# A change to a kernel

A Trainium2 kernel in raw Bass. Each change is traced through the code before it is run; then its result is given, and at the end why.

## The inputs

From the reference program:

~~~python
kernel_name = 'mk_gnn_preln_d1_gnn_r8_69c336'
_drawn_inputs = setup_inputs
def setup_inputs(seed: int=0):
    np.random.seed(seed)
    _w = jnp.asarray
    def _rec_inputs():
        import jax
        import jax.numpy as jnp
        _gk = jax.random.key(seed)
        x = -0.0003713 + 1 * jax.random.normal(jax.random.fold_in(_gk, 1), (12500, 128), jnp.float32)
        _s = jax.random.randint(jax.random.fold_in(_gk, 2), (100000,), 0, 12500, jnp.int32)
        _d = jax.random.randint(jax.random.fold_in(_gk, 3), (100000,), 0, 12500, jnp.int32)
        _loop = jnp.arange(12500, dtype=jnp.int32)
        src = jnp.concatenate([_s, _d, _loop])
        dst = jnp.concatenate([_d, _s, _loop])
        _o = jnp.argsort(dst, stable=True)
        src = src[_o]
        dst = dst[_o]
        return (x, src, dst)
    x, src, dst = _rec_inputs()
    def _L0_gnn_setup():
        import jax, jax.numpy as jnp
        import numpy as np
        N = 12500
        E = 100000
        IN = 128
        OUT = 128
        def layer_norm(x, g, b, eps=1e-05):
            m = x.mean(-1, keepdims=True)
            v = jnp.mean((x - m) ** 2, axis=-1, keepdims=True)
            return (x - m) * jax.lax.rsqrt(v + eps) * g + b
        key = jax.random.key(seed)
        ks = jax.random.split(key, 8)
        s = 1.0 / np.sqrt(IN)
        x = jax.random.normal(ks[0], (N, IN), jnp.float32)
        edge_index = jax.random.randint(ks[1], (2, E), 0, N)
        batch = jnp.zeros((N,), jnp.int32)
        W1a = jax.random.normal(ks[2], (IN, IN), jnp.float32) * s
        W1b = jax.random.normal(ks[3], (IN, IN), jnp.float32) * s
        ln1_g = jnp.ones((IN,), jnp.float32)
        ln1_b = jnp.zeros((IN,), jnp.float32)
        ln2_g = jnp.ones((IN,), jnp.float32)
        ln2_b = jnp.zeros((IN,), jnp.float32)
        w = jnp.ones((IN,), jnp.float32)
        W2a = jax.random.normal(ks[4], (IN, 2 * IN), jnp.float32) * (1.0 / np.sqrt(2 * IN))
        W2b = jax.random.normal(ks[5], (OUT, IN), jnp.float32) * s
        return {'x': x, 'edge_index': edge_index, 'batch': batch, 'W1a': W1a, 'W1b': W1b, 'ln1_g': ln1_g, 'ln1_b': ln1_b, 'w': w, 'ln2_g': ln2_g, 'ln2_b': ln2_b, 'W2a': W2a, 'W2b': W2b}
    _L0_gnn_all = _L0_gnn_setup()
    _L0_gnn_in = {k: v for k, v in _L0_gnn_all.items() if k in ('W1a', 'W1b', 'ln1_g', 'ln1_b', 'w', 'ln2_g', 'ln2_b', 'W2a', 'W2b')}
    del _L0_gnn_all
    return {'x': x, 'src': src, 'dst': dst, 'L0_gnn_W1a': _L0_gnn_in['W1a'], 'L0_gnn_W1b': _L0_gnn_in['W1b'], 'L0_gnn_ln1_g': _L0_gnn_in['ln1_g'], 'L0_gnn_ln1_b': _L0_gnn_in['ln1_b'], 'L0_gnn_w': _L0_gnn_in['w'], 'L0_gnn_ln2_g': _L0_gnn_in['ln2_g'], 'L0_gnn_ln2_b': _L0_gnn_in['ln2_b'], 'L0_gnn_W2a': _L0_gnn_in['W2a'], 'L0_gnn_W2b': _L0_gnn_in['W2b']}
def setup_inputs(seed=0):
    import zlib
    import numpy as np
    out = dict(_drawn_inputs(seed))
    spreads = {'L0_gnn_ln1_g': (1.0, 0.2),
     'L0_gnn_ln1_b': (0.0, 0.1),
     'L0_gnn_w': (1.0, 0.2),
     'L0_gnn_ln2_g': (1.0, 0.2),
     'L0_gnn_ln2_b': (0.0, 0.1)}
    factors = {}
    for name, (base, spread) in spreads.items():
        noise = np.random.default_rng([zlib.crc32(name.encode()), seed]).standard_normal(out[name].shape)
        drawn = base * np.exp(spread * noise) if base else spread * noise
        out[name] = jnp.asarray(drawn.astype(out[name].dtype))
    for name, factor in factors.items():
        out[name] = (out[name] * factor).astype(out[name].dtype)
    return out
~~~

## The kernel

This version passes the check below. Parts that the changes do not touch are left out, as marked.

~~~python
import math
from contextlib import ExitStack
import concourse.bass as bass
from concourse import mybir
F32 = mybir.dt.float32
BF16 = mybir.dt.bfloat16
F16 = mybir.dt.float16
I32 = mybir.dt.int32
ALU = mybir.AluOpType
ACT = mybir.ActivationFunctionType
AX = mybir.AxisListType
ds = bass.ds
P = 128
EPS = 1e-5
BATCH = 7
DN = 14
DWIN = 12
DCOL = 128
STRIDE = 136
CH = 6
NCH = 6
NPRE = 6
RAWS = 71
WIN = 64
PER = DN + CH * NCH
TICKS = CH * NCH
HALF = TICKS // 2
WIDTH = 704
ROW = 386
def gnn_kernel(nc, x, src, dst, W1a, W1b, ln1_g, ln1_b, w, ln2_g, ln2_b, W2a, W2b, out):
    N, D = x.shape
    E, = src.shape
    NT = -(-N // P)
# ... lines 34 to 37 left out
    NB = NT // BATCH
    FULL = E // P
    TAIL = E - FULL * P
    PRE = NPRE * CH
    NP = (ET - PRE) // PER
    REST = ET - PRE - NP * PER
    NM = NPRE + NP * NCH
    NS = NM + -(-REST // CH)
# ... lines 46 to 56 stand in the diff
        if s < NM:
            return PRE + (s - NPRE) // NCH * PER + DN + (s - NPRE) % NCH * CH
        return PRE + NP * PER + (s - NM) * CH
    def chunk_tiles(s):
# ... lines 61 to 63 left out
    def begins(r):
        return PRE + TICKS * r
    def raw_of(s, k):
        g, last = divmod(s - NPRE, NCH // 2)
        return g if last == NCH // 2 - 1 and k == CH - 1 and 0 <= g < NRAW else None
    def raw_tile(g):
        return PRE + g // 2 * PER + DN + CH * (NCH // 2) * (g % 2 + 1) - 1
    fills, filled = {}, {}
    for s in range(NS):
        for k in range(chunk_tiles(s)):
            if raw_of(s, k) is None:
                fills[s % 4, k] = fills.get((s % 4, k), 0) + 1
# ... lines 76 to 85 left out
    done = [0] + [settled(PRE + r * PER) for r in range(1, NP + 1)]
    origin = [t * P for t in done]
    added, order = {}, 1
    for s in range(NS):
# ... lines 90 to 96 left out
    for r in range(NP - 1):
        fresh = range(done[r], done[r + 1])
        assert len(fresh) <= 4, (r, len(fresh))
        for i, t in enumerate(fresh):
            start[t] = begins(r + 1) + 5 + i * (9 if len(fresh) > 2 else 14)
    T_LAST = begins(NP)
    free = [start[t] + 15 for t in range(done[NP - 1] - 2, done[NP - 1])]
    free = dict(zip((done[NP - 1] % 2, 1 - done[NP - 1] % 2), free)) | {2: T_LAST, 3: T_LAST}
    after = {}
    for t in range(done[NP - 1], NT):
        after[t] = T_LAST + 5
        if t >= done[NP]:
            s = next((s for s in range(NM, NS) if settled(chunk_first(s) + chunk_tiles(s)) > t), NS - 1)
# ... lines 110 to 114 left out
    before = [None] * NT
    for t in range(NT):
        turn[t] = lane[:t + 1].count(lane[t])
        before[t] = max((i for i in range(t) if lane[i] == lane[t]), default=None)
        assert before[t] is None or start[t] >= start[before[t]] + 15
        assert t == 0 or start[t] > start[t - 1]
    def nodes_at(p):
        return [(t, p - start[t]) for t in range(NT) if 0 <= p - start[t] < 16]
    def sums_after(t):
        r = next((r for r in range(NP) if done[r + 1] > t), NP)
        if r < NP:
            return added["dense", r], r % 2, origin[r]
# ... lines 127 to 147 stand in the diff
        end = (b + 1) * BATCH * ROW // 2 - (NT * ROW // 2 - NT * D)
        return min(NB - 3, (end - 1) // (BATCH * D)) + 1 if end > 0 else 0
    def combine_tick(r):
        return begins(r + 1)
    table = nc.dram_tensor("messages", [NPAD, D], F32, kind="Internal").ap()
    with ExitStack() as ctx:
        def sb(name, shape, dt=F32):
            return ctx.enter_context(nc.sbuf_tensor(name, shape, dt))
        def sem(name):
            return ctx.enter_context(nc.semaphore(name))
        def part(whole, at, *shape):
            size = 1
            for n in shape:
                size *= n
            a = whole[:, at:at + size]
            names = "abc"[:len(shape)]
            return a.rearrange(f"p ({' '.join(names)}) -> p {' '.join(names)}", **dict(zip(names, shape)))
        TAB = NT * ROW // 2
        XOFF = TAB - NT * D
        mem = sb("mem", [P, TAB + NRAW * D])
        parts = mem[:, 0:TAB].bitcast(BF16).rearrange("p (t c) -> p t c", c=ROW)
        x_flat = mem[:, XOFF:TAB]
        x_all = part(mem, XOFF, NT, D)
# ... lines 171 to 187 stand in the diff
        xn, hn, hT, z1, aT, z2, fT, hid, res = (lane_buffers(i) for i in range(9))
        src_raw = part(gh, 0, EB, P).bitcast(I32)
        src_f = part(gh, EB * P, EB, P)
        dst_raw = part(nodes, 0, EB, P).bitcast(I32)
        dst_f = part(nodes, EB * P, EB, P)
        w_nat = part(nodes, 2 * EB * P, 5, P)
# ... lines 194 to 206 stand in the diff
        key = sb("key", [P, EB * P])
        key_low = idx[:, :].bitcast(F32)
        idx_dense = idx[:, PRE:PRE + NP * PER].rearrange("p (r k) -> p r k", k=PER)[:, :, 0:DN]
        low_dense = key_low[:, PRE:PRE + NP * PER].rearrange("p (r k) -> p r k", k=PER)[:, :, 0:DN]
        off_i = sb("off_i", [1, ND], I32)
        base_i = sb("base_i", [1, NP + NS], I32)
# ... lines 213 to 220 left out
        iota_r = sb("iota_r", [P, NT * DWIN], F16)
# ... lines 222 to 231 left out
        st1 = sb("st1", [P, 2, BATCH, 6])
        mean2, apart, spread, apart2, var1, sd1 = (
            sb(n, [P, 2, BATCH]) for n in ("mean2", "apart", "spread", "apart2", "var1", "sd1"))
# ... lines 235 to 246 left out
        d_sum = sb("d_sum", [DCOL, 2 * D])
        spot = sb("spot", [DCOL, P])
        drow = e_h[0:1, :].bitcast(I32)
        gT = e_hT
        ps = ctx.enter_context(nc.psum_tensor("ps", [P, 8, 512], F32))
        flat = ps[:, :, :].rearrange("p b c -> p (b c)")
        psT = [flat[:, 0:BATCH * P], flat[:, 1024:1024 + BATCH * P]]
        psR = [flat[:, 2048:2048 + BATCH * P], flat[:, 3072:3072 + BATCH * P]]
# ... lines 255 to 261 stand in the diff
        pEh, pEr, pD, pDc = (ps[:, 7, i * P:(i + 1) * P] for i in range(4))
        pDD = ps[:, 7, 2 * P:4 * P].rearrange("p (k n) -> p k n", k=2)
        src_pad, dst_pad, x_pad = sem("src_pad"), sem("dst_pad"), sem("x_pad")
        src_in, dst_in = sem("src_in"), sem("dst_in")
        w_in, vec_in = sem("w_in"), sem("vec_in")
        ident_zero, consts, iota_set, iota_cast = sem("ident_zero"), sem("consts"), sem("iota_set"), sem("iota_cast")
        src_cast, dst_cast = sem("src_cast"), sem("dst_cast")
# ... lines 269 to 275 stand in the diff
        acc_zero = sem("acc_zero")
        x_in = [sem("x_in0"), sem("x_in1")]
        m_stats, m_joined, m_var, m_std, m_rstd, m_norm = (sem(n) for n in ("m_stats", "m_joined", "m_var", "m_std", "m_rstd", "m_norm"))
        m_h, m_hT, m_hTs, m_r, m_relu = (sem(n) for n in ("m_h", "m_hT", "m_hTs", "m_r", "m_relu"))
        r_out = [sem("r_out0"), sem("r_out1")]
        c_high, c_rest, c_mid, c_low = (sem(n) for n in ("c_high", "c_rest", "c_mid", "c_low"))
        r_set, built, taken, applied = sem("r_set"), sem("built"), sem("taken"), sem("applied")
        d_summed, spot_set, d_turned = sem("d_summed"), sem("spot_set"), sem("d_turned")
        got = [[sem(f"got{q}_{k}") for k in range(CH)] for q in range(4)]
        gathers_begun = sem("gathers_begun")
        hot_made, hot_ready, chunk_used = sem("hot_made"), sem("hot_ready"), sem("chunk_used")
        sums_set = sem("sums_set")
        xn_in = [sem(f"xn_in{i}") for i in range(4)]
        first_in, x_src_in = sem("first_in"), sem("x_src_in")
        e_var, e_std, e_rstd, e_norm, e_hs, e_turned, e_copied, e_made, e_msg = (
            sem(n) for n in ("e_var", "e_std", "e_rstd", "e_norm", "e_hs", "e_turned", "e_copied", "e_made", "e_msg"))
        u_h, u_hT, u_hTs = sem("u_h"), sem("u_hT"), sem("u_hTs")
        u_sums = sem("u_sums")
        u_raw, u_small, u_var, u_std, u_scale, u_z1, u_z1T, u_aT, u_y = (
            sem(n) for n in ("u_raw", "u_small", "u_var", "u_std", "u_scale", "u_z1", "u_z1T", "u_aT", "u_y"))
        u_var2, u_std2, u_scale2, u_z2, u_z2T, u_fT, u_hid, u_hids, u_o, u_res = (
            sem(n) for n in ("u_var2", "u_std2", "u_scale2", "u_z2", "u_z2T", "u_fT", "u_hid", "u_hids", "u_o", "u_res"))
        res_out = [sem(f"res_out{i}") for i in range(4)]
        g_idx, g_row, g_got, g_turned, g_copied, g_sum = (
            sem(n) for n in ("g_idx", "g_row", "g_got", "g_turned", "g_copied", "g_sum"))
# ... lines 301 to 303 left out
        block = ctx.enter_context(nc.Block())
        @block.sync
        def _(sp):
            a, step = raw_tile(0), raw_tile(1) - raw_tile(0)
            for i in range(2):
                sp.dma_start(idx_first[:, i, :],
                             src[PRE * P:(PRE + NR0 // 2 * PER) * P].rearrange("(r k p) -> p r k", k=PER, p=P)[:, :, a - PRE + i * step],
                             allow_slow_non_contiguous=True).then_inc(first_in, 16)
            def load_edges(a, raw, pad, came):
                full = (EB - 1) * P
                sp.dma_start(raw[:, 0:EB - 1, :],
                             a[0:full * P].rearrange("(b p e) -> p b e", p=P, e=P)).then_inc(came, 16)
                sp.wait_ge(pad, 1)
                sp.dma_start(raw[0:FULL - full, EB - 1, :],
                             a[full * P:FULL * P].rearrange("(p e) -> p e", e=P)).then_inc(came, 16)
                sp.dma_start(raw[FULL - full:FULL - full + 1, EB - 1, 0:TAIL],
                             a[FULL * P:E].rearrange("(p e) -> p e", p=1)).then_inc(came, 16)
            def load_x(i, q):
                if not (isinstance(i, int) and i == 0):
                    sp.wait_ge(x_in[q], 16 * i)
                sp.dma_start(x_all[:, ds((2 * i + q) * BATCH, BATCH), :], x[ds((2 * i + q) * BATCH * P, BATCH * P), :]
                             .rearrange("(t p) d -> p t d", p=P)).then_inc(x_in[q], 16)
            def store_batch(i, q, last=False):
                b = 2 * i + q
                sp.wait_ge(m_relu, b + 1)
                rows = rb[:, q, :].rearrange("p (t d) -> p t d", d=D) if last else x_all[:, ds(b * BATCH, BATCH), :]
                sp.dma_start(table[ds(b * BATCH * P, BATCH * P), :].rearrange("(t p) d -> p t d", p=P),
# ... lines 331 to 333 left out
            for k, m in enumerate(weights):
                sp.dma_start(w_nat[:, k, :], m).then_inc(w_in, 16)
# ... lines 336 to 339 left out
            for k, v in enumerate(vectors):
                sp.dma_start(vec[:, k:k + 1], v.rearrange("(p o) -> p o", o=1)).then_inc(vec_in, 16)
            AHEAD = 4
            with sp.Fori(2, AHEAD) as i:
                for q in range(2):
                    load_x(i, q)
            with sp.Fori(0, NB // 2 - AHEAD - 1) as i:
# ... lines 347 to 353 left out
            sp.wait_ge(x_in[1], 16 * (NB // 2 - 1))
            sp.wait_ge(x_pad, 1)
            sp.dma_start(x_all[:, NT - BATCH:NT - 1, :], x[(NT - BATCH) * P:(NT - 1) * P, :]
                         .rearrange("(t p) d -> p t d", p=P)).then_inc(x_in[1], 16)
            sp.dma_start(x_all[0:LAST, NT - 1, :], x[(NT - 1) * P:N, :]).then_inc(x_in[1], 16)
            with sp.Fori(NB // 2 - AHEAD, NB // 2 - 1) as i:
                for q in range(2):
                    store_batch(i, q)
            for q in range(2):
                store_batch(NB // 2 - 1, q, last=True)
            def load_tile(t, q, last=False):
                rows = LAST if last else P
                sp.dma_start(xn[q][0:rows, :], x[ds(t * P, rows), :]).then_inc(xn_in[q], 16)
            def store_tile(t, q, last=False):
                rows = LAST if last else P
                sp.wait_ge(u_res, t + 1)
                sp.dma_start(out[ds(t * P, rows), :], res[q][0:rows, :]).then_inc(res_out[q], 16)
            sp.wait_ge(flag_set, 1)
            flag = sp.value_load(flag_i[0:1, 0:1], min_val=0, max_val=1)
            with sp.If(flag == 0):
                load_tile(0, 0)
                load_tile(1, 1)
# ... lines 376 to 382 stand in the diff
                    store_tile(t, lane[t], last=t == NT - 1)
                    for i in range(t + 1, NT):
                        if before[i] == t:
                            load_tile(i, lane[i], last=i == NT - 1)
                for q in range(4):
                    sp.wait_ge(res_out[q], 16 * lane.count(q))
            with sp.Else():
                sp.dma_start(drow[:, :], dst[0:P].rearrange("(o e) -> o e", o=1)).then_inc(g_row, 16)
                with sp.Fori(1, FULL) as j:
                    sp.wait_ge(g_sum, j)
                    sp.dma_start(drow[:, :], dst[ds(j * P, P)].rearrange("(o e) -> o e", o=1)).then_inc(g_row, 16)
                sp.wait_ge(g_sum, FULL)
                sp.dma_start(drow[:, 0:TAIL], dst[FULL * P:E].rearrange("(o e) -> o e", o=1)).then_inc(g_row, 16)
                load_tile(0, 0)
                load_tile(1, 1)
                with sp.Fori(0, NT // 2 - 2) as i:
# ... lines 399 to 404 left out
                load_tile(NT - 1, 1, last=True)
                store_tile(NT - 2, 0)
                store_tile(NT - 1, 1, last=True)
                for q in range(2):
                    sp.wait_ge(res_out[q], 16 * (NT // 2))
        @block.gpsimd
        def _(pool):
# ... lines 412 to 416 left out
            nc.gpsimd.iota(iota_f, pattern=[[1, NT * DWIN]], base=0, channel_multiplier=0,
# ... lines 418 to 422 left out
            for g in range(NRAW):
                if g == NR0:
                    pool.wait_ge(idx_set, 1)
                index = idx_first[:, g % 2, g // 2:g // 2 + 1] if g < NR0 else idx[:, raw_tile(g):raw_tile(g) + 1]
                nc.gpsimd.indirect_dma_start(
# ... lines 428 to 434 stand in the diff
            flag = pool.value_load(flag_i[0:1, 0:1], min_val=0, max_val=1)
            def gather(s, k, index):
                return nc.gpsimd.indirect_dma_start(
                    out=gat[:, s % 4, k * D:(k + 1) * D], out_offset=None, in_=table,
                    in_offset=bass.IndirectOffsetOnAxis(ap=index, axis=0))
            with pool.If(flag == 0):
                for s in range(NS):
                    if s >= 4:
                        pool.wait_ge(chunk_used, s - 3)
                    for k in range(chunk_tiles(s)):
                        if raw_of(s, k) is None:
                            at = chunk_first(s) + k
                            gather(s, k, idx[:, at:at + 1]).then_inc(got[s % 4][k], 16)
# ... lines 448 to 457 left out
        @block.tensor
        def _(pe):
            pe.wait_ge(consts, 3)
            pe.wait_ge(src_cast, 1)
            def turn_edges(f, turned):
                for b in range(EB):
                    last = nc.tensor.transpose(flat[:, b * P:(b + 1) * P], f[:, b, :], ident[:, :])
                last.then_inc(turned, 1)
            turn_edges(src_f, src_turned)
            pe.wait_ge(w_in, 16 * len(weights))
            for k in range(len(weights)):
                last = nc.tensor.transpose(flat[:, 2048 + k * P:2048 + (k + 1) * P], w_nat[:, k, :], ident[:, :])
            last.then_inc(w_turned, 1)
            pe.wait_ge(idx_set, 1)
            pe.wait_ge(w_set, 1)
            def turn_h(i, q):
# ... lines 474 to 477 left out
                for k in range(BATCH):
                    last = nc.tensor.transpose(psT[q][:, k * P:(k + 1) * P], hb[:, q, k, :], ident[:, :])
                last.then_inc(m_hT, 1)
            def multiply_h(i, q):
# ... lines 482 to 485 left out
                for k in range(BATCH):
                    last = nc.tensor.matmul(psR[q][:, k * P:(k + 1) * P], hTb[:, q, k * P:(k + 1) * P], W1aT,
                                            start=True, stop=True)
                last.then_inc(m_r, 1)
# ... lines 490 to 500 left out
            by_period = key[0:1, PRE:PRE + NP * PER].rearrange("p (r k) -> p r k", k=PER)
            nc.tensor.matmul(ps[:, 6, 0:ND], ones[0:1, :], by_period[:, :, 0:DN], start=True, stop=True)
            nc.tensor.matmul(ps[:, 5, 0:NP * NCH], ones[0:1, :], by_period[:, :, DN:PER:CH], start=True, stop=True)
            nc.tensor.matmul(ps[:, 4, 0:NPRE], ones[0:1, :], key[0:1, 0:PRE:CH], start=True, stop=True)
            nc.tensor.matmul(ps[:, 4, NPRE:NPRE + NS - NM], ones[0:1, :], key[0:1, PRE + NP * PER:ET:CH],
                             start=True, stop=True).then_inc(base_sent, 1)
            pe.wait_ge(bad_set, 1)
            nc.tensor.matmul(ps[0:1, 7, 0:1], ones[:, 0:1], bad[:, 8:9], start=True, stop=True).then_inc(bad_summed, 1)
# ... lines 509 to 549 left out
            def add_tile(s, k):
# ... lines 551 to 554 left out
                n = chunk_tiles(s)
                last = nc.tensor.matmul(psS[s % 2], gat[:, s % 4, k * D:(k + 1) * D], hot[:, s % 4, k, :],
                                        start=k == 0, stop=k == n - 1)
                if k == n - 1:
# ... lines 559 to 583 stand in the diff
                pe.wait_ge(spot_set, r + 1)
                pe.wait_ge(e_msg, min(2 * r + 2, NRAW))
                nc.tensor.matmul(pD, d_sum[:, 0:D], spot[:, :], start=True, stop=True)
                nc.tensor.matmul(pDc, d_sum[:, D:2 * D], spot[:, :], start=True, stop=True).then_inc(d_turned, 1)
            flag = pe.value_load(flag_i[0:1, 0:1], min_val=0, max_val=1)
            with pe.If(flag == 0):
                for p in range(TICKS_ALL):
# ... lines 591 to 595 left out
                    for t, o in nodes_at(p):
                        q = lane[t]
                        if o == 0:
                            if q > 1:
                                pe.wait_ge(taken, NBUILD)
                            turn_node_h(t, q, before[t])
                        if o == 1:
                            count, side, first = sums_after(t)
                            pe.wait_ge(sums_set, count)
                            at = t * P - first
                            sums(t, q, acc[:, side, at:at + P], cnt[:, side, at:at + P])
# ... lines 607 to 614 left out
                        if o == 13:
                            project(t, q)
                    g, o = divmod(p - PRE, HALF)
                    if 0 <= g < NRAW and o == 6:
# ... lines 619 to 626 stand in the diff
                    for r in range(NP):
                        if p == combine_tick(r) + 2:
                            place(r)
            with pe.Else():
                def turn_tile(j, first):
# ... lines 632 to 634 left out
                    nc.tensor.transpose(ps[:, 0, 0:P], gat[:, 0, 0:P], ident[:, :]).then_inc(g_turned, 1)
# ... lines 636 to 649 left out
        @block.scalar
        def _(act):
# ... lines 652 to 656 left out
            def normalise(i, q):
# ... lines 658 to 661 left out
                for k in range(BATCH):
                    t = b * BATCH + k
                    last = nc.scalar.activation(hb[:, q, k, :], x_flat[:, ds(t * D, D)], ACT.Relu,
                                                scale=rs_all[:, ds(t, 1)], bias=nm_all[:, ds(t, 1)])
                last.then_inc(m_h, 1)
            def relu(i, q, last=False):
                b = 2 * i + q
                act.wait_ge(m_r, b + 1)
                if last:
                    act.wait_ge(iota_cast, 1)
                rows = rb[:, q, :] if last else x_flat[:, ds(b * BATCH * D, BATCH * D)]
# ... lines 673 to 693 left out
            relu(i, 0, last=True)
            relu(i, 1, last=True)
            def messages(b):
                rows = rb[:, b % 2, :] if b >= NB - 2 else x_flat[:, b * BATCH * D:(b + 1) * BATCH * D]
                return rows.rearrange("p (t d) -> p t d", d=D)
            def part_of(b, k):
                return parts[:, b * BATCH:(b + 1) * BATCH, k * D:(k + 1) * D]
            def high_part(b):
                if covered(b):
                    act.wait_ge(c_low, covered(b))
                nc.scalar.copy(part_of(b, 0), messages(b)).then_inc(c_high, 1)
            def mid_part(b):
                act.wait_ge(c_rest, b + 1)
                nc.scalar.copy(part_of(b, 1), messages(b)).then_inc(c_mid, 1)
            def columns_of(batch):
                return nc.values_load_multi_w_load_instructions(
                    off_i[0:1, batch * DN:(batch + 1) * DN], engines=[mybir.EngineType.Activation],
                    min_val=0, max_val=STRIDE - DWIN, skip_runtime_bounds_check_because="the flag says that they are in range")[1]
# ... lines 712 to 725 stand in the diff
            def node_h(t, q, n):
                act.wait_ge(xn_in[q], 16 * n)
                nc.scalar.activation(hn[q], xn[q], ACT.Relu, scale=rs_all[:, ds(t, 1)],
                                     bias=nm_all[:, ds(t, 1)]).then_inc(u_h, 1)
            def keep_node_h(t, q, n):
                act.wait_ge(u_hT, t + 1)
                nc.scalar.copy(hT[q], pT[q]).then_inc(u_hTs, 1)
# ... lines 733 to 756 left out
            def raw_keep(g):
                act.wait_ge(e_turned, g + 1)
                nc.scalar.copy(e_hT[:, :], pEh).then_inc(e_copied, 1)
# ... lines 760 to 768 left out
            with act.If(flag == 0):
                for q in range(2):
                    act.wait_ge(r_out[q], 16 * (NB // 2))
                high_part(0)
                for p in range(TICKS_ALL):
# ... lines 774 to 780 stand in the diff
                        if o == 0:
                            keep_node_h(*at)
                        if o == 2:
                            std_sum(*at)
                        if o == 5:
                            scale_agg(*at)
                        if o == 7:
                            std_mix(*at)
                        if o == 10:
                            scale_fx(*at)
                        if o == 12:
                            relu_hidden(*at)
                    g, o = divmod(p - PRE, HALF)
# ... lines 794 to 800 left out
                        raw_relu(g)
                    if p in convert_at:
                        b = convert_at[p]
                        behind = b + 1 < NB and covered(b + 1) <= b
# ... lines 805 to 815 stand in the diff
                        act.wait_ge(c_low, NB)
            with act.Else():
                act.wait_ge(g_sum, ET)
                def one_node(t, q, n):
# ... lines 820 to 824 left out
        @block.vector
        def _(dve):
# ... lines 827 to 841 left out
            nc.vector.tensor_copy(iota_r[:, :], iota_f[:, :]).then_inc(iota_cast, 1)
            def base_at(s):
                return ND + (s - NPRE if NPRE <= s < NM else NP * NCH + (s if s < NPRE else NPRE + s - NM))
            def find_keys():
# ... lines 846 to 850 left out
                nc.vector.tensor_copy(base_b[:, 0:ND], ps[:, 6, 0:ND])
                nc.vector.tensor_copy(base_b[:, ND:ND + NP * NCH], ps[:, 5, 0:NP * NCH])
                nc.vector.tensor_copy(base_b[:, ND + NP * NCH:ND + NS], ps[:, 4, 0:NPRE + NS - NM]).then_inc(prep, 1)
                dve.wait_ge(prep, 2)
                by_period = key[:, PRE:PRE + NP * PER].rearrange("p (r k) -> p r k", k=PER)
                dense_b = base_b[:, 0:ND].rearrange("p (r j) -> p r j", j=DN)
                chunk_b = base_b[:, ND:ND + NP * NCH].rearrange("p (r c) -> p r c", c=NCH)
                nc.vector.tensor_tensor(off_b, dense_b, dense_b[:, :, 0:1].broadcast_to([P, NP, DN]),
                                        ALU.subtract).then_inc(prep, 1)
                dve.wait_ge(dst_set, 1)
                nc.vector.tensor_tensor(by_period[:, :, 0:DN], by_period[:, :, 0:DN], dense_b, ALU.subtract)
                for c in range(NCH):
                    a = DN + c * CH
                    nc.vector.tensor_tensor(by_period[:, :, a:a + CH], by_period[:, :, a:a + CH],
                                            chunk_b[:, :, c:c + 1].broadcast_to([P, NP, CH]), ALU.subtract)
                for s in (*range(NPRE), *range(NM, NS)):
                    tiles, at = key[:, chunk_first(s):chunk_first(s) + chunk_tiles(s)], base_at(s)
                    nc.vector.tensor_scalar(tiles, tiles, base_b[:, at:at + 1], None, ALU.subtract)
                nc.vector.tensor_tensor(rel[:, 0:ND].rearrange("p (r j) -> p r j", j=DN), dense_b[0:1, :, :],
                                        shift_o[:, 0:NP].unsqueeze(2).broadcast_to([1, NP, DN]), ALU.subtract)
                nc.vector.tensor_tensor(rel[:, ND:ND + NP * NCH].rearrange("p (r c) -> p r c", c=NCH), chunk_b[0:1, :, :],
                                        shift_o[:, 0:NP].unsqueeze(2).broadcast_to([1, NP, NCH]), ALU.subtract)
                nc.vector.tensor_copy(rel[:, ND + NP * NCH:ND + NP * NCH + NPRE],
                                      base_b[0:1, ND + NP * NCH:ND + NP * NCH + NPRE])
                nc.vector.tensor_scalar(rel[:, ND + NP * NCH + NPRE:ND + NS], base_b[0:1, ND + NP * NCH + NPRE:ND + NS],
# ... lines 876 to 878 left out
                nc.vector.tensor_tensor(off_b, off_b, iota_n[:, 0:DN].unsqueeze(1).broadcast_to([P, NP, DN]),
                                        ALU.add).then_inc(prep, 1)
                nc.vector.tensor_copy(base_i[:, 0:NP], rel[:, 0:ND].rearrange("p (r j) -> p r j", j=DN)[:, :, 0])
                nc.vector.tensor_copy(base_i[:, NP:NP + NS], rel[:, ND:ND + NS])
                first_tiles, last_tiles = key[:, 0:PRE], key[:, PRE + NP * PER:ET]
                nc.vector.tensor_reduce(bad[:, 0:1], by_period[:, :, DN:PER], AX.XY, ALU.max)
                nc.vector.tensor_reduce(bad[:, 1:2], last_tiles, AX.X, ALU.max)
                nc.vector.tensor_reduce(bad[:, 10:11], first_tiles, AX.X, ALU.max)
                nc.vector.tensor_reduce(bad[:, 2:3], by_period[:, :, 0:DN], AX.XY, ALU.max)
                nc.vector.tensor_reduce(bad[0:1, 3:4], rel[:, ND:ND + NS], AX.X, ALU.max)
                nc.vector.tensor_reduce(bad[0:1, 5:6], rel[:, 0:ND], AX.X, ALU.max)
                nc.vector.tensor_reduce(bad[:, 6:7], key[:, 0:ET], AX.X, ALU.min)
                nc.vector.tensor_reduce(bad[0:1, 7:8], rel[:, 0:ND + NS], AX.X, ALU.min)
                dve.wait_ge(prep, 5)
                nc.vector.tensor_copy(off_i[:, :].rearrange("p (r j) -> p r j", j=DN), off_b[0:1, :, :])
                nc.vector.tensor_reduce(bad[0:1, 4:5], off_b[0:1, :, DN - 1], AX.X, ALU.max)
                nc.vector.tensor_tensor(past[:, :, 1:DN], off_b[:, :, 1:DN], off_b[:, :, 0:DN - 1], ALU.subtract)
                nc.vector.tensor_tensor(past[:, :, 0], off_b[:, :, DN - 1], by_period[:, :, DN - 1], ALU.add).then_inc(prep, 1)
                dve.wait_ge(prep, 6)
                nc.vector.scalar_tensor_tensor(out=by_period[:, :, 0:DN], in0=parted, scalar=float(DWIN),
                                               in1=by_period[:, :, 0:DN], op0=ALU.mult, op1=ALU.add)
                nc.vector.tensor_reduce(bad[:, 9:10], past[:, :, 1:DN], AX.XY, ALU.min)
                nc.vector.tensor_reduce(bad[:, 11:12], past[:, :, 1:DN], AX.XY, ALU.max)
                nc.vector.tensor_reduce(bad[:, 12:13], past[:, :, 0], AX.X, ALU.max).then_inc(prep, 1)
# ... lines 903 to 915 left out
                nc.vector.tensor_scalar(flag_i[:, :], ps[0:1, 7, 0:1], 1.0, None, ALU.min).then_inc(flag_set, 1)
            def find_places():
                nc.vector.tensor_scalar(past, off_b, iota_p[:, 0:1], None, ALU.is_le).then_inc(pos_made, 1)
                dve.wait_ge(pos_made, 1)
                nc.vector.tensor_scalar(off_b[:, :, 0], off_b[:, :, DN - 1], float(DWIN), iota_p[:, 0:1],
                                        ALU.add, ALU.is_le).then_inc(pos_made, 1)
                nc.vector.tensor_reduce(pos[:, :], past, AX.X, ALU.add).then_inc(pos_made, 1)
                dve.wait_ge(pos_made, 3)
                nc.vector.scalar_tensor_tensor(out=pos[:, :], in0=off_b[:, :, 0], scalar=float(2 * P), in1=pos[:, :],
                                               op0=ALU.mult, op1=ALU.subtract).then_inc(pos_made, 1)
                dve.wait_ge(pos_made, 4)
                nc.vector.tensor_scalar(pos[:, :], pos[:, :], iota_p[:, 0:1], 1.0, ALU.add, ALU.add).then_inc(pos_made, 1)
# ... lines 928 to 939 left out
            def spreads(i, q, extra=0):
                b = 2 * i + q
                dve.wait_ge(x_in[q], 16 * (i + 1) + extra)
                for k in range(BATCH):
                    last = nc.vector.bn_stats(st1[:, q, k, :], x_flat[:, ds((b * BATCH + k) * D, D)])
                last.then_inc(m_stats, 1)
# ... lines 946 to 956 left out
            def scales(i, q):
                b = 2 * i + q
                dve.wait_ge(m_std, b + 1)
                nc.vector.reciprocal(rs_all[:, ds(b * BATCH, BATCH)], sd1[:, q, :]).then_inc(m_rstd, 1)
                dve.wait_ge(m_rstd, b + 1)
                nc.vector.scalar_tensor_tensor(out=nm_all[:, ds(b * BATCH, BATCH)], in0=mean2[:, q, :], scalar=-0.5,
                                               in1=rs_all[:, ds(b * BATCH, BATCH)],
# ... lines 964 to 993 left out
            def messages(b):
                rows = rb[:, b % 2, :] if b >= NB - 2 else x_flat[:, b * BATCH * D:(b + 1) * BATCH * D]
                return rows.rearrange("p (t d) -> p t d", d=D)
            def part_of(b, k):
                return parts[:, b * BATCH:(b + 1) * BATCH, k * D:(k + 1) * D]
# ... lines 999 to 1001 left out
            def low_part(b):
                dve.wait_ge(c_mid, b + 1)
                nc.vector.tensor_tensor(part_of(b, 2), messages(b), part_of(b, 1), ALU.subtract)
                nc.vector.memset(parts[:, b * BATCH:(b + 1) * BATCH, 3 * D:3 * D + 1], 1.0).then_inc(c_low, 1)
# ... lines 1006 to 1018 stand in the diff
                if s >= 4:
                    dve.wait_ge(chunk_used, s - 3)
                nc.vector.tensor_tensor(hot[:, s % 4, 0:n, :], win.unsqueeze(1).broadcast_to([P, n, WIN]),
# ... lines 1022 to 1027 left out
            def add_chunk(s):
                side, count, at = chunk_period(s) % 2, added["chunk", s], NP + base_at(s) - ND
                at = dve.value_load(base_i[0:1, at:at + 1], min_val=0, max_val=WIDTH - WIN)
                dve.wait_ge(chunk_used, s + 1)
                dve.wait_ge(sums_set, count - 1)
# ... lines 1033 to 1039 stand in the diff
                if r == 0:
                    dve.wait_ge(pos_made, 5)
                nc.vector.tensor_scalar(spot[:, :], iota_n[:, :], pos[:, r:r + 1], None,
                                        ALU.is_equal).then_inc(spot_set, 1)
            def add_dense(r):
                side, count = r % 2, added["dense", r]
                at = dve.value_load(base_i[0:1, r:r + 1], min_val=0, max_val=WIDTH - P)
                dve.wait_ge(d_turned, r + 1)
                dve.wait_ge(sums_set, count - 1)
                nc.vector.tensor_tensor(both[:, side, :, ds(at, P)], both[:, side, :, ds(at, P)], pDD,
# ... lines 1050 to 1109 left out
            with dve.If(flag == 0):
                for s in range(2):
                    ready_hot(s)
                    ready_counts(s)
# ... lines 1114 to 1119 stand in the diff
                        if p % CH == 0 and 0 < p // CH < NS:
                            add_chunk(p // CH - 1)
                        if p == END:
                            add_chunk(NS - 1)
# ... lines 1124 to 1131 left out
                        for t, o in nodes_at(p):
                            at = t, lane[t], turn[t]
                            if o == 2:
                                agg_stats(*at)
                            if o == 3:
                                agg_norm(*at)
                            if o == 7:
                                mix_stats(*at)
                            if o == 8:
                                mix_norm(*at)
                            if o == 14:
                                residual(*at)
                        g, o = divmod(p - PRE, HALF)
# ... lines 1145 to 1147 left out
                            raw_scale(g)
                        if p % CH == 1 and p // CH + 2 < NS:
                            ready_hot(p // CH + 2)
                        if p % CH == 2 and p // CH + 2 < NS:
# ... lines 1152 to 1160 stand in the diff
                        if b and covered(b) < b:
                            low_part(b - 1)
                        if b + 1 == NB or covered(b + 1) > b:
                            low_part(b)
            with dve.Else():
# ... lines 1166 to 1169 left out
                def add_edges(j, n):
                    dve.wait_ge(g_row, 16 * (j + 1))
                    dve.wait_ge(g_turned, j + 1)
                    nc.vector.tensor_copy(gT[:, :], ps[:, 0, 0:P]).then_inc(g_copied, 1)
                    dve.drain()
                    with dve.Fori(0, n) as e:
                        at = dve.value_load(drow[0:1, ds(e, 1)], min_val=0, max_val=N - 1)
                        nc.vector.tensor_tensor(acc_full[:, ds(at, 1)], acc_full[:, ds(at, 1)], gT[:, ds(e, 1)], ALU.add)
                        nc.vector.tensor_tensor(cnt_full[:, ds(at, 1)], cnt_full[:, ds(at, 1)], ones[0:1, 0:1], ALU.add)
                        dve.drain()
                    dve.drain().then_inc(g_sum, 1)
                with dve.Fori(0, FULL) as j:
                    nc.vector.tensor_copy(idx_now[:, 0:1], idx[:, ds(j, 1)]).then_inc(g_idx, 1)
# ... lines 1183 to 1210 left out
~~~

## The check

Each version is built for the chip and then run in the instruction-level simulator with its race detector on. The run must end, and the outputs must be finite and agree with the reference within bounds. A version can fail by a data race, a semaphore race, a deadlock, NaN or inf, wrong values, a read of memory that it has not written, or a refusal by the build. The simulator fills memory that was never written with NaN and refuses most reads of bytes that still belong to an earlier tile.

## Change 1, to the kernel above

~~~diff
--- before.py
+++ after.py
@@ -46,11 +46,11 @@
     ND = NP * DN
     NRAW = min(RAWS, 2 * NP)
     NR0 = 10
-    HI = (NT + NT // 2 % 2 + 1) // 2 // 2 * 2
-    HIS = ((0, HI), (HI, NT))
+    HI = -(-NT // 3)
+    HIS = ((0, HI), (HI, 2 * HI), (2 * HI, NT))
     END = PRE + NP * TICKS + REST
     assert D == P and NT % BATCH == 0 and NB % 2 == 0 and 0 < REST and TAIL and EB * P >= ET
-    assert all((b - a) % 2 == 0 and (b - a) // 2 * DWIN <= 512 for a, b in HIS)
+    assert HI * DWIN <= 512
     def chunk_first(s):
         if s < NPRE:
             return s * CH
@@ -127,21 +127,18 @@
         s = next((s for s in range(NM, NS) if settled(chunk_first(s) + chunk_tiles(s)) > t), NS - 1)
         return added["chunk", s], NP % 2, origin[NP]
     def build_of(b):
-        return b // (2 * DN), b // DN % 2, b % DN
-    NBUILD = 2 * DN * NP
-    build_tick = {b: (PRE - 1) * b // DN for b in range(DN)}
-    for b in range(DN, NBUILD):
-        half, j = b // DN - 1, b % DN
-        build_tick[b] = PRE + HALF * half + 1 + int(1.2 * j)
-    build_at = {p: b for b, p in build_tick.items()}
+        return b // (3 * DN), b // DN % 3, b % DN
+    NBUILD = 3 * DN * NP
+    build_at = {}
+    for b in range(NBUILD):
+        r, h, j = build_of(b)
+        p = begins(r - 1) + 14 + TICKS // 3 * h + TICKS // 3 * j // DN
+        build_at[p] = build_at.get(p, []) + [b]
     def applies_at(p):
         r, o = (p - PRE) // TICKS, (p - PRE) % TICKS
-        if 0 <= r < NP and 2 <= o < HALF:
-            i, n = o - 2, HALF - 2
-            return r, range(HI * i // n, HI * (i + 1) // n)
-        if 0 <= r < NP and o >= HALF:
-            i, n = o - HALF, HALF
-            return r, range(HI + (NT - HI) * i // n, HI + (NT - HI) * (i + 1) // n)
+        if 0 <= r < NP and o >= 2:
+            i, n = o - 2, TICKS - 2
+            return r, range(NT * i // n, NT * (i + 1) // n)
         return r, range(0)
     convert_at = {(PRE - 1) * b // NB: b for b in range(NB)}
     def covered(b):
@@ -171,17 +168,18 @@
         x_src = part(mem, TAB, NRAW, D)
         acc_full = mem[:, 0:NPAD]
         cnt_full = mem[0:1, NPAD:2 * NPAD]
-        blocks = sb("blocks", [P, HI * STRIDE])
-        A = blocks[:, :].bitcast(BF16).rearrange("p (h i c) -> p h i c", h=2, c=STRIDE)
+        blocks = sb("blocks", [P, NT * STRIDE // 2])
+        A = blocks[:, :].bitcast(BF16).rearrange("p (i c) -> p i c", c=STRIDE)
         gh = sb("gh", [P, 4 * CH * (D + WIN)])
         gat = part(gh, 0, 4, CH * D)
         hot = part(gh, 4 * CH * D, 4, CH, WIN)
         nodes = sb("nodes", [P, 4 * WIDTH + 18 * D])
         both = nodes[:, 0:4 * WIDTH].rearrange("p (s k n) -> p s k n", s=2, k=2)
         acc, cnt = both[:, :, 0, :], both[0:1, :, 1, :]
-        ones_hot = sb("ones_hot", [P, HI * DWIN + DN * P // 2])
-        R = ones_hot[:, 0:HI * DWIN].bitcast(BF16).rearrange("p (q c) -> p q c", q=2)
-        low = ones_hot[:, HI * DWIN:HI * DWIN + DN * P // 2].bitcast(BF16).rearrange("p (j c) -> p j c", j=DN)
+        RW = 3 * HI * DWIN // 2
+        ones_hot = sb("ones_hot", [P, RW + DN * P // 2])
+        R = ones_hot[:, 0:RW].bitcast(BF16).rearrange("p (q c) -> p q c", q=3)
+        low = ones_hot[:, RW:RW + DN * P // 2].bitcast(BF16).rearrange("p (j c) -> p j c", j=DN)
         def lane_buffers(i):
             return [part(nodes, 4 * WIDTH + (2 * i + q) * D, D) for q in range(2)] + \
                 [part(blocks, (2 * i + q) * D, D) for q in range(2)]
@@ -194,13 +192,13 @@
         base_b = nodes[:, 2 * EB * P + 5 * P:2 * EB * P + 5 * P + ND + NS]
         hb = part(blocks, 0, 2, BATCH, D)
         hTb = part(blocks, 2 * BATCH * D, 2, BATCH * P)
-        RB = HI * STRIDE - 2 * BATCH * D
+        RB = NT * STRIDE // 2 - 2 * BATCH * D
         rb = part(blocks, RB, 2, BATCH * D)
         iota_f = blocks[:, RB:RB + NT * DWIN]
         parted = part(blocks, 4 * BATCH * D, NP, DN).bitcast(I32)
         off_b = part(blocks, 4 * BATCH * D + ND, NP, DN)
-        past = part(blocks, 4 * BATCH * D + 2 * ND, NP, DN)
-        assert 4 * BATCH * D + 3 * ND <= RB
+        past = part(ones_hot, ND + NS + 1, NP, DN)
+        assert 4 * BATCH * D + 2 * ND <= RB and 2 * ND + NS + 1 <= RW + DN * P // 2
         rel = ones_hot[0:1, 0:ND + NS]
         hot_sum = sb("hot_sum", [P, 4, WIN])
         idx = sb("idx", [P, EB * P], I32)
@@ -255,7 +253,7 @@
         psS = [ps[:, q, 0:WIN] for q in range(2)]
         psC = [ps[:, q, WIN:2 * WIN] for q in range(2)]
         psSC = [ps[:, q, 0:2 * WIN].rearrange("p (k n) -> p k n", k=2) for q in range(2)]
-        psA = ps[:, 2:4, :]
+        psA = [ps[:, 2 + q, :] for q in range(2)]
         psD = ps[0:DCOL, 4, 0:3 * D + 1]
         pSum, pY, pOut, pT = ([ps[:, bank, a:a + P] for bank in (5, 6, 2, 3)] for a in (0, 128, 256, 384))
         pCnt = [ps[:, bank, 256:257] for bank in (5, 6, 2, 3)]
@@ -269,7 +267,7 @@
         src_turned, dst_turned = sem("src_turned"), sem("dst_turned")
         idx_set, dst_set = sem("idx_set"), sem("dst_set")
         base_sent, prep, pos_made, low_made = sem("base_sent"), sem("prep"), sem("pos_made"), sem("low_made")
-        a_zero = sem("a_zero")
+        a_zero, rest_zero = sem("a_zero"), sem("rest_zero")
         bad_set, bad_summed, flag_set = sem("bad_set"), sem("bad_summed"), sem("flag_set")
         w_turned, w_set = sem("w_turned"), sem("w_set")
         vec_set, diag_set = sem("vec_set"), sem("diag_set")
@@ -376,7 +374,7 @@
                 late = next(t for t in range(NT) if lane[t] > 1)
                 for t in range(NT):
                     if start[t] + 20 > start[late] and (t == 0 or start[t - 1] + 20 <= start[late]):
-                        sp.wait_ge(applied, 2 * NP)
+                        sp.wait_ge(applied, 3 * NP)
                         for i in range(late, NT):
                             if before[i] is None:
                                 load_tile(i, lane[i], last=i == NT - 1)
@@ -428,7 +426,7 @@
                     out=x_src[:, g, :], out_offset=None, in_=x,
                     in_offset=bass.IndirectOffsetOnAxis(ap=index, axis=0)).then_inc(x_src_in, 16)
             pool.wait_ge(m_r, NB)
-            nc.gpsimd.memset(blocks[:, 0:HI * STRIDE // 2], 0.0).then_inc(a_zero, 1)
+            nc.gpsimd.memset(blocks[:, 0:4 * BATCH * D], 0.0).then_inc(a_zero, 1)
             pool.wait_ge(flag_set, 1)
             for q in range(2):
                 pool.wait_ge(r_out[q], 16 * (NB // 2))
@@ -559,25 +557,23 @@
                     last.then_inc(chunk_used, 1)
             def build(b):
                 batch, h, j = build_of(b)
-                n = (HIS[h][1] - HIS[h][0]) // 2 * DWIN
+                n = (HIS[h][1] - HIS[h][0]) * DWIN
                 pe.wait_ge(r_set, b + 1)
-                if b:
-                    pe.wait_ge(taken, b)
-                for i in range(2):
-                    last = nc.tensor.matmul(psA[:, i, 0:n], low[:, j, :], R[:, b % 2, i * n:(i + 1) * n],
-                                            start=True, stop=True)
-                last.then_inc(built, 1)
+                if b >= 2:
+                    pe.wait_ge(taken, b - 1)
+                nc.tensor.matmul(psA[b % 2][:, 0:n], low[:, j, :], R[:, b % 3, 0:n],
+                                 start=True, stop=True).then_inc(built, 1)
             def apply(r, hi):
-                h = hi >= HI
-                if hi in (0, HI):
-                    pe.wait_ge(taken, 2 * DN * r + DN * (h + 1))
+                h = hi // HI
+                if hi % HI == 0:
+                    pe.wait_ge(taken, 3 * DN * r + DN * (h + 1))
                 if hi == 0 and r:
                     pe.wait_ge(d_summed, r)
                 if r == 0 and hi % BATCH == 0:
                     pe.wait_ge(c_low, hi // BATCH + 1)
-                last = nc.tensor.matmul(psD, A[:, int(h), hi - HIS[h][0], 0:DCOL], parts[:, hi, 0:3 * D + 1],
+                last = nc.tensor.matmul(psD, A[:, hi, 0:DCOL], parts[:, hi, 0:3 * D + 1],
                                         start=hi == 0, stop=hi == NT - 1)
-                if hi in (HI - 1, NT - 1):
+                if hi + 1 == HIS[h][1]:
                     last.then_inc(applied, 1)
             def place(r):
                 pe.wait_ge(d_summed, r + 1)
@@ -619,8 +615,8 @@
                         turn_raw(g)
                     if 0 <= g < NRAW and o == 8:
                         multiply_raw(g)
-                    if p in build_at:
-                        build(build_at[p])
+                    for b in build_at.get(p, ()):
+                        build(b)
                     r, his = applies_at(p)
                     for hi in his:
                         apply(r, hi)
@@ -712,14 +708,16 @@
             def take_block(b, at):
                 batch, h, j = build_of(b)
                 hi0, hi1 = HIS[h]
-                n = (hi1 - hi0) // 2
+                n = (hi1 - hi0) * DWIN
                 act.wait_ge(built, b + 1)
                 if batch:
-                    act.wait_ge(applied, 2 * batch - 1 + h)
+                    act.wait_ge(applied, 3 * batch - 2 + h)
                 elif j == 0:
-                    act.wait_ge(a_zero, h + 1)
-                nc.scalar.copy(A[:, h, 0:2 * n, ds(at, DWIN)].rearrange("p (b i) c -> p b i c", b=2),
-                               psA[:, :, 0:n * DWIN].rearrange("p b (i c) -> p b i c", c=DWIN)).then_inc(taken, 1)
+                    act.wait_ge(a_zero, 1)
+                    if h:
+                        act.wait_ge(rest_zero, h)
+                nc.scalar.copy(A[:, hi0:hi1, ds(at, DWIN)],
+                               psA[b % 2][:, 0:n].rearrange("p (i c) -> p i c", c=DWIN)).then_inc(taken, 1)
             def take_sums(t, q, n):
                 nc.scalar.copy(acc[:, q, 0:P], acc_full[:, ds(t * P, P)]).then_inc(u_sums, 1)
                 nc.scalar.copy(cnt[:, q, 0:P], cnt_full[:, ds(t * P, P)]).then_inc(u_sums, 1)
@@ -774,7 +772,7 @@
                     for t, o in nodes_at(p + 2):
                         if o == 0:
                             if lane[t] > 1:
-                                act.wait_ge(applied, 2 * NP)
+                                act.wait_ge(applied, 3 * NP)
                             node_h(t, lane[t], turn[t])
                     for t, o in nodes_at(p):
                         at = t, lane[t], turn[t]
@@ -805,11 +803,11 @@
                         if behind:
                             high_part(b + 1)
                         mid_part(b)
-                    if p in build_at:
-                        batch, h, j = build_of(build_at[p])
+                    for block in build_at.get(p, ()):
+                        batch, h, j = build_of(block)
                         if h == 0 and j == 0:
                             columns = columns_of(batch)
-                        take_block(build_at[p], columns[j])
+                        take_block(block, columns[j])
                     if p in convert_at and b + 1 < NB and not behind:
                         high_part(b + 1)
                     if p == PRE - 1:
@@ -1006,13 +1004,13 @@
             def ready_block(b):
                 batch, h, j = build_of(b)
                 (hi0, hi1), at = HIS[h], PRE + batch * PER + j
-                if b >= 2:
-                    dve.wait_ge(built, b - 1)
+                if b >= 3:
+                    dve.wait_ge(built, b - 2)
                 if b == 0:
                     dve.wait_ge(low_made, 2)
                 if h == 0:
                     nc.vector.tensor_scalar(low[:, j, :], iota_l[:, :], key_low[:, at:at + 1], None, ALU.is_equal)
-                nc.vector.tensor_scalar(R[:, b % 2, 0:(hi1 - hi0) * DWIN], iota_r[:, hi0 * DWIN:hi1 * DWIN],
+                nc.vector.tensor_scalar(R[:, b % 3, 0:(hi1 - hi0) * DWIN], iota_r[:, hi0 * DWIN:hi1 * DWIN],
                                         key[:, at:at + 1], None, ALU.is_equal).then_inc(r_set, 1)
             def ready_hot(s):
                 n, a = chunk_tiles(s), chunk_first(s)
@@ -1033,7 +1031,7 @@
                 nc.vector.tensor_tensor(both[:, side, :, ds(at, WIN)], both[:, side, :, ds(at, WIN)], psSC[s % 2],
                                         ALU.add).then_inc(sums_set, 1)
             def sum_dense(r):
-                dve.wait_ge(applied, 2 * r + 2)
+                dve.wait_ge(applied, 3 * r + 3)
                 nc.vector.tensor_reduce(d_sum[:, 0:D], psD[:, 0:3 * D].rearrange("p (k d) -> p d k", k=3), AX.X, ALU.add)
                 nc.vector.tensor_copy(d_sum[:, D:2 * D], psD[:, 3 * D:3 * D + 1].broadcast_to([DCOL, D])).then_inc(d_summed, 1)
             def ready_spot(r):
@@ -1114,6 +1112,8 @@
                 nc.vector.memset(both, 0.0).then_inc(sums_set, 1)
                 part_sources()
                 find_places()
+                dve.wait_ge(pos_made, 5)
+                nc.vector.memset(blocks[:, 4 * BATCH * D:RB], 0.0).then_inc(rest_zero, 1)
                 dve.wait_ge(x_src_in, 16 * NRAW)
                 for p in range(-1, TICKS_ALL):
                     if p >= 0:
@@ -1152,9 +1152,9 @@
                             ready_counts(p // CH + 2)
                     if p == PRE - 1:
                         dve.wait_ge(c_low, NB)
-                        nc.vector.memset(blocks[:, HI * STRIDE // 2:HI * STRIDE], 0.0).then_inc(a_zero, 1)
-                    if p + 1 in build_at:
-                        ready_block(build_at[p + 1])
+                        nc.vector.memset(blocks[:, RB:NT * STRIDE // 2], 0.0).then_inc(rest_zero, 1)
+                    for b in build_at.get(p + 1, ()):
+                        ready_block(b)
                     if p in convert_at:
                         b = convert_at[p]
                         rest_of(b)
~~~

### Trace

1. The diff in order:
 - `HI`/`HIS`: two ranges of table tiles become three.
 - `build_of`, `NBUILD`, `build_at`, `applies_at`: new schedule, lists of blocks per tick.
 - `blocks` resized, `A` loses its half axis, `RW` and `R` get three slots, `low` moves.
 - `RB` moves; `past` moves from `blocks` to `ones_hot`.
 - `psA` becomes two single banks, 2 and 3.
 - New semaphore `rest_zero`; `applied` thresholds go to 3 per period (sync, ACT, DVE).
 - Pool memset now covers `0:4*BATCH*D`.
 - `build`, `apply`, `take_block`, `ready_block`, `sum_dense` recounted.
 - DVE gains an early memset, and its later memset starts at `RB`.

2. Constants. NT=98, NB=14, ET=1661, PRE=36, PER=50, NP=32, ND=448, NM=198, NS=203. HI=33, so `HIS` is (0,33),(33,66),(66,98). The widest block is 396 columns, under 512, so each matmul stays in one 2 KiB bank. `blocks` is 98*68=6664 words, down from 6800. `RW`=594, and `ones_hot` is 1490 words, down from 1496. No space is added.

3. Setup aliases. `hb` is 0..1792, `hTb` 1792..3584, `parted` 3584..4032, `off_b` 4032..4480, `RB`=4872, `rb` 4872..6664. `iota_f` ends at 6048. Nothing new overlaps inside `blocks`. `past` is words 652..1100 of `ones_hot`, and `rel` ends at 651. Could `low` (from word 594) be written while `past` lives? `low` is written by DVE in `ready_block`, first at loop tick 13, after `find_places` and the new `dve.wait_ge(pos_made, 5)`. The last read of `past` is the reduce behind `pos_made` 3. Closed.

4. Zeroing of `A`, in words: h=0 is 0..2244, h=1 is 2244..4488, h=2 is 4488..6664. The pool clears 0..3584 after `m_r` reaches NB, when PE has read all of `hTb`, and therefore ACT has finished with `hb`. DVE clears 3584..4872 and raises `rest_zero` to 1, then 4872..6664 at tick 35, raising it to 2. `take_block` in batch 0 at j=0 waits `a_zero` 1 for every h and `rest_zero` h. For h=1 that covers 2244..3584 and 3584..4488. For h=2 it covers 4488..4872 (increment 1) and 4872..6664 (increment 2). All of A is zero before its first copy.

5. Is the early DVE memset safe over `off_b`? Its last reader in `find_places` is the `scalar_tensor_tensor` behind `pos_made` 4; `ready_spot` also treats 5 as the total. The wait on 5 precedes the memset. `off_i` was copied in `find_keys`. The body of `part_sources` is left out, but it is called earlier on the same engine and the later wait on `pos_made` 5 follows it. The late memset covers `rb`: the printed `c_low` wait at NB still stands before it, and ACT waited `r_out` before its first conversion. Meanwhile ACT's h=1 copies at ticks 26..37 end at word 4488, disjoint from 4872.

6. Build schedule, r=0: the base is begins(-1)+14=14. Offsets 12*j//14 for j=0..13 are 0,0,1,2,3,4,5,6,6,7,8,9,10,11. So h=0 runs at ticks 14..25, h=1 at 26..37, h=2 at 38..49. The next batch starts at 50. Order of b is ascending, and lists hold at most two. DVE readies tick p+1's list at the end of tick p, beginning with p=13. The h=2 start at 38 lies after the memset at 35.

7. R slots. `ready_block` for b=3 waits `built` 1, so block 0, the previous reader of slot 0, is done. For b=42: `built` 40 means block 39 done, slot 0. For b=1343: `built` 1341 covers block 1340. `low[:, j]` is rewritten at b=42r+j; its last reader is block b-14, completed under the same wait. Closed.

8. PSUM slots. `build` b=2 waits `taken` 1, so bank 2 has been copied; in the middle, b=43 waits 42, so block 41 is copied out of bank 3. PE writes one bank while ACT reads the other. The Trainium skill's PSUM page makes a collision a matter of the same bank and quadrant, and here the banks differ. Lanes 2 and 3 also use banks 2 and 3, but `pe.wait_ge(taken, NBUILD)` with 1344 holds them until the last copy.

9. `apply`. With 34 ticks, r=0 has hi=0 at tick 38, hi=32 and 33 at tick 49 (range 31..33), hi=65 at tick 60, hi=66 at tick 61 and hi=97 at tick 71. At hi=0 the wait is `taken` 14, at 33 it is 28, at 66 it is 42: exactly the copied blocks of each h. `applied` rises at hi=32, 65 and 97, three per period. The last period waits 42*31+42=1344 before hi=66.

10. Reuse of A. Batch 1, h=0 waits `applied` 1, h=1 waits 2, h=2 waits 3, at ticks 50, 62 and 74, against applications ending at 49, 60 and 71. Batch 31, h=2 waits 93, three per period through period 30. No tile is overwritten before PE reads it. `sum_dense` waits 3r+3, and `apply` at hi=0 still waits `d_summed` r, so `psD` is not restarted early. `columns` is loaded at h=0, j=0 and held for three h, with the next load only at the next batch.

11. Can the waits close a cycle? A pair at tick 21 (b=7, 8) has DVE at tick 20 waiting `built` 5 and 6, so block 5, built at tick 18 plus nothing later than PE tick 19. Block 5's build needs `taken` 4, block 3, ACT tick 16. ACT's `mid_part` at tick p waits `c_rest` from DVE tick p, which comes after DVE's readying; that readying needs ACT only from earlier ticks. For the second of a pair, PE waits the copy of a block from an earlier tick. At batch 1 the ACT wait for `applied` 1 at tick 50 is met by PE at 49, whose builds need no later ACT work. No cycle.

12. Late lanes. Buffers of lanes 2 and 3 occupy up to word 2304 of `blocks`. The sync loads and ACT's `node_h` wait `applied` 3*NP=96, when all periods are applied. The outer thresholds agree with the new count; the printed waits leave no old 2*NP.

13. Operands. `take_block` copies fp32 PSUM `[128, n, 12]` to bf16 SBUF with matching shapes (33 or 32 tiles), element aligned. The matmul reads `low` `[128,128]` and R `[128,396]`, both bf16. `A[:, hi, 0:128]` with stride 136 is a plain row slice.

14. The riskiest new access is ACT's first write to A across three separately zeroed regions. The `a_zero` 1 and `rest_zero` h waits close it, together with `pos_made` 5 before the early memset. Slots, thresholds and bank use all close. The forecast is a pass, with some doubt left for undisplayed users of `ones_hot` or `parted`.

Verdict before the run: it passes the check (chance of passing: 88 in 100).

### Result

The version failed with a data race.

~~~text
RaceCondition: Single-core race (core 0)
WRITE(blocks) without proper synchronization with prior op WRITE(blocks) which is Activation instruction #140, but this WRITE is only synchronized with Activation instructions through #137.
Prior Instruction I-17929 : ACT TensorCopy out=[dt.bfloat16@blocks_set:R[Activation_tmp_17932][[13328, 128], [136, 33], [1, 12]]] in=[dt.float32@ps_set+1024:[[4096, 128], [1, 396]]]  update:S[taken]++1
Current Instruction I-17935 : ACT TensorCopy out=[dt.bfloat16@blocks_set:R[Activation_tmp_17938][[13328, 128], [136, 33], [1, 12]]] in=[dt.float32@ps_set+1536:[[4096, 128], [1, 396]]]  update:S[taken]++1
~~~

## Trying a fix

Both instructions are ACT copies from `take_block`: `ps_set+1024` is bank 2, `ps_set+1536` bank 3, so an even block and an odd one, and 33 tiles mean h=0 or 1. They write 12-column windows into rows of `A` of stride 136. Neighbouring offsets likely step by less than 12, so the later copy must replace the earlier one's tail. Before the change, PE's `pe.wait_ge(taken, b)` ordered copy b-1 before matmul b, hence before copy b. `pe.wait_ge(taken, b - 1)` stops at copy b-2, and block 1 waits for no copy. Queue order on ACT does not finish the earlier write. A repair must order copy b after copy b-1. Waiting on ACT keeps the two banks; restoring PE's wait would undo them. `R`, `low` and the banks keep their own waits.

~~~diff
--- before.py
+++ after.py
@@ -711,4 +711,6 @@
                 n = (hi1 - hi0) * DWIN
                 act.wait_ge(built, b + 1)
+                if b:
+                    act.wait_ge(taken, b)
                 if batch:
                     act.wait_ge(applied, 3 * batch - 2 + h)
~~~

Copy b now starts only after `taken` has counted copies 0 to b-1, so each overlapping window is written in order, across pairs in one tick too. The count is exact, and copy b-1 precedes the wait on ACT, so no cycle arises. PE may still fill the other bank during a copy. No space is added. The remaining risk is a second fault behind the first, in the moved `past`, the early memset or left-out lines. Chance of passing: 86 in 100.

The patched version passed the check.

The run confirms that waiting for the previous copy closes the race, with no second fault behind it; the patched version was not run on a chip. The patch cures the fault and leaves both banks, so matmul b may still run during copy b-1. At j=0 the wait orders more than needed, since copy b-1 wrote another `h`'s tiles. The printed code shows no other place to mend.

## Why change 1 failed

The rule comes from the message: queue order on ACT does not order two overlapping writes. Some neighbouring windows must overlap: `dst` is sorted, so the offsets rise, and `columns_of` bounds them by 0 and `STRIDE - DWIN`, 124, so 13 steps average under 9.6 against a width of 12. Before, PE's wait protected them. The Trainium skill's ScalarE page has back-to-back ACTIVATEs overlapping by about 93 ns, an overlap in time and not an order of writes; whether a chip would land these two writes in the wrong order, the run does not show.

The trace in hindsight. Step 8 is true of the banks but incomplete. It tested `if b >= 2: pe.wait_ge(taken, b - 1)` only for the PSUM slot: "PE writes one bank while ACT reads the other". It assumed that bank reuse was all the removed `pe.wait_ge(taken, b)` protected. Step 10 then ordered copies into `A` only against PE's reads, and no step compared two consecutive destinations `ds(at, DWIN)`. Step 14's claim that slots and thresholds all close left out that pair; the patched version adds its wait.

Step 11 also misplaced a pair: blocks 7 and 8 are built at tick 20, not 21, and readied at 19. Its conclusion of no cycle does not depend on this.

To carry over. When a PSUM buffer is doubled and the producer's wait on the evacuation moves back by one, check whether the old wait also ordered the evacuating copies among themselves, above all where their destinations are register-held windows that can overlap.
